# Macaron block: top-two expert feed-forward, Taylor attention, second expert feed-forward

A Trainium2 kernel in Tile, and a series of changes to it. Each change is traced through the code, then its result is given.

The kernel runs a routed feed-forward pass, an attention pass and a second routed feed-forward pass over eight batch units of 512 tokens, with `T` = 4. `Route.prep` normalises two units, picks two of eight experts per token, counts tokens in `counts` and scatters rows by indirect DMA into the DRAM buffer `xg`. `Tiles.plan` turns the counts into registers and biases, and `tiles` then pipelines `load`, `turn`, `first`, `second` and `back` over 23 tiles of 256 rows per group. Python generators interleave routing, planning, attention steps and tile stages, and the last loop chains every engine's instructions in the order in which they were traced, except that the writes in `alone` are chained only behind the last instruction outside it. PSUM is fully divided: two double-bank `big` slots, two `acc` slots and two `mis` slots.

## The inputs

The reference program's inputs, by name, type and shape:

~~~text
L0_attn_x: float32 [8, 512, 128]
L0_attn_gamma: float32 [128]
L0_attn_w_q: float32 [128, 128]
L0_attn_w_kv: float32 [128, 256]
L0_attn_w_out: float32 [128, 128]
L0_ffn_gate_w: float32 [8, 128]
L0_ffn_gate_b: float32 [8]
L0_ffn_w1: float32 [8, 128, 512]
L0_ffn_b1: float32 [8, 512]
L0_ffn_w2: float32 [8, 512, 128]
L0_ffn_b2: float32 [8, 128]
~~~

## The kernel

This version passes the check below.

~~~python
from contextlib import ExitStack
from itertools import chain
import concourse.bass as bass
import concourse.tile as tile
from concourse import mybir
from concourse.masks import make_identity
from concourse._compat import with_exitstack
F32 = mybir.dt.float32
I32 = mybir.dt.int32
AF = mybir.ActivationFunctionType
ALU = mybir.AluOpType
AX = mybir.AxisListType
PSUM = bass.MemoryType.PSUM
P = 128
HEADS = 8
DH = 16
SLOT = 32
NS = 4
E = 8
LN_EPS = 1e-5
NORM_MIN = 1e-12
DEN_MIN = 1e-5
RSQRT_SEED = float(0x5F3759DF)
N = 256
GROUPS = 2
STEPS = 8
@with_exitstack
def macaron_kernel(ctx: ExitStack, tc: tile.TileContext, x, gamma, w_q, w_kv, w_out, gate_wT, gate_b, w1, b1T, w2, b2, out):
    nc = tc.nc
    B, S, D = x.shape
    H = w1.shape[2]
    T = S // P
    NC = H // P
    GB = B // GROUPS
    GT = GB * T
    NT = (2 * GB * S + E * (N - 1)) // N
    CAP = GB * S + N
    Q = E * NC + 1
    ROWS = E * CAP + N
    const = ctx.enter_context(tc.tile_pool(name="const", bufs=1))
    prep = ctx.enter_context(tc.tile_pool(name="prep", bufs=2))
    work = ctx.enter_context(tc.tile_pool(name="work", bufs=2))
    small = ctx.enter_context(tc.tile_pool(name="small", bufs=3))
    ps_big = ctx.enter_context(tc.tile_pool(name="ps_big", bufs=2, space=PSUM))
    ps_acc = ctx.enter_context(tc.tile_pool(name="ps_acc", bufs=2, space=PSUM))
    ps_mis = ctx.enter_context(tc.tile_pool(name="ps_mis", bufs=2, space=PSUM))
    def psum_misc(name):
        return ps_mis.tile([P, S], F32, tag="mis", name=name)
    def row(t, b):
        return t[b].rearrange("(p t) d -> p t d", t=T)
    x_all = const.tile([P, B * T, D], F32, name="x_all")
    xs = [x_all[:, bass.ts(b, T), :] for b in range(B)]
    gwT = const.tile([P, E], F32, name="gwT")
    gb = const.tile([P, 1, E], F32, name="gb")
    b1s = const.tile([P, E, NC], F32, name="b1s")
    b2rows = const.tile([Q, D], F32, name="b2rows")
    gam = const.tile([P, 1], F32, name="gam")
    wq_raw = const.tile([P, HEADS * DH], F32, name="wq_raw")
    wkv_raw = const.tile([P, 2 * HEADS * DH], F32, name="wkv_raw")
    wo = const.tile([P, D], F32, name="wo")
    nc.sync.dma_start(xs[0], row(x, 0))
    nc.scalar.dma_start(gwT, gate_wT)
    nc.scalar.dma_start(gb[:, 0, :], gate_b.partition_broadcast(P))
    nc.scalar.dma_start(b1s, b1T)
    nc.gpsimd.memset(b2rows, 0.0)
    nc.scalar.dma_start(b2rows[0 : E * NC : NC, :], b2)
    for b in range(1, B):
        nc.sync.dma_start(xs[b], row(x, b))
    nc.sync.dma_start(gam, gamma.rearrange("(d one) -> d one", one=1))
    nc.sync.dma_start(wq_raw, w_q)
    nc.sync.dma_start(wkv_raw, w_kv)
    nc.sync.dma_start(wo, w_out)
    ident = const.tile([P, P], F32, name="ident")
    make_identity(nc, ident)
    all_ones = const.tile([P, P], F32, name="all_ones")
    nc.gpsimd.memset(all_ones, 1.0)
    below = const.tile([P, P], F32, name="below")
    nc.gpsimd.affine_select(out=below, in_=all_ones, compare_op=ALU.is_gt, fill=0.0, base=0, pattern=[[1, P]], channel_multiplier=-1)
    region = const.tile([P, 1, E], F32, name="region")
    for e in range(E):
        nc.gpsimd.memset(region[:, :, e : e + 1], float(e * CAP))
    iota_n = const.tile([P, NT], F32, name="iota_n")
    iota_i = const.tile([P, NT], I32, name="iota_i")
    nc.gpsimd.iota(iota_i, pattern=[[1, NT]], base=0, channel_multiplier=0)
    nc.vector.tensor_copy(iota_n, iota_i)
    before = const.tile([Q, Q], F32, name="before")
    qi = const.tile([Q, 3], I32, name="qi")
    qf = const.tile([Q, 3], F32, name="qf")
    nc.gpsimd.iota(qi[:, 0:1], pattern=[[0, 1]], base=0, channel_multiplier=1)
    nc.vector.tensor_scalar(qi[:, 1:2], qi[:, 0:1], NC.bit_length() - 1, None, ALU.arith_shift_right)
    nc.vector.tensor_scalar(qi[:, 2:3], qi[:, 0:1], NC - 1, None, ALU.bitwise_and)
    nc.vector.tensor_copy(qf, qi)
    lead = const.tile([Q, 1], F32, name="lead")
    nc.vector.tensor_scalar(lead, qf[:, 2:3], 0.0, None, ALU.is_equal)
    qe = const.tile([Q, Q], I32, name="qe")
    nc.gpsimd.iota(qe, pattern=[[1, Q]], base=0, channel_multiplier=0)
    nc.vector.tensor_scalar(qe, qe, NC.bit_length() - 1, None, ALU.arith_shift_right)
    nc.vector.tensor_copy(before, qe)
    nc.vector.tensor_scalar(before, before, qf[:, 1:2], lead, ALU.is_gt, ALU.mult)
    chunk_of = const.tile([Q, NC, NT], F32, name="chunk_of")
    for c in range(NC):
        nc.vector.tensor_scalar(chunk_of[:, c, :], iota_n[0:Q], 0.0, float(c), ALU.mult, ALU.add)
    nc.vector.tensor_scalar(chunk_of, chunk_of, qf[:, 2:3], None, ALU.is_equal)
    last = const.tile([Q, 1], F32, name="last")
    nc.vector.tensor_scalar(last, qf[:, 1:2], float(E), None, ALU.is_equal)
    spare = const.tile([Q, 1], F32, name="spare")
    nc.vector.tensor_scalar(spare, last, 4.0 * NT, None, ALU.mult)
    which = const.tile([Q, 3], F32, name="which")
    nc.vector.tensor_scalar(which[:, 0:1], qf[:, 1:2], lead, None, ALU.mult)
    nc.vector.scalar_tensor_tensor(which[:, 0:1], last, -float(E), which[:, 0:1], ALU.mult, ALU.add)
    nc.vector.tensor_scalar(which[:, 1:2], qf[:, 1:2], float(CAP), None, ALU.mult)
    nc.vector.tensor_copy(which[:, 2:3], lead)
    steps = const.tile([1, 2 * NT], F32, name="steps")
    nc.vector.memset(steps, 0.0)
    nc.vector.tensor_scalar(steps[:, NT : 2 * NT], iota_n[0:1], float(N), None, ALU.mult)
    b1T32 = const.tile([Q, P], F32, name="b1T32")
    alone = set()
    def apart(key, i):
        tc.declare_no_dep(i.ins, group=key, reason="rows of their own")
        tc.add_to_no_dep_group(key, i.ins)
        alone.add(i.ins.name)
    dram = ctx.enter_context(tc.tile_pool(name="dram", bufs=1, space=bass.MemoryType.DRAM))
    xg = [[dram.tile([ROWS, D], F32, name=f"xg{i}_{g}") for g in range(GROUPS)] for i in range(2)]
    yg = [[dram.tile([NT * N, D], F32, name=f"yg{i}_{g}") for g in range(GROUPS)] for i in range(2)]
    choices = [const.tile([P, 2, B * T, E], F32, name=f"choices{i}") for i in range(2)]
    at = [const.tile([P, 2, B * T], F32, name=f"at{i}") for i in range(2)]
    rows = [const.tile([P, 2, B * T], I32, name=f"rows{i}") for i in range(2)]
    yrows = [const.tile([P, 2, B * T], I32, name=f"yrows{i}") for i in range(2)]
    gates = [const.tile([P, 2, B * T], F32, name=f"gates{i}") for i in range(2)]
    runs = {}
    for n in (1, 2):
        runs[n] = const.tile([P, E * n * T], F32, name=f"runs{n}")
        nc.gpsimd.memset(runs[n], 1.0)
        nc.gpsimd.memset(runs[n][:, 0 : E * n * T : n * T], 0.0)
    counts = [[[const.tile([P, E], F32, name=f"counts{i}_{g}_{b}") for b in range(GB + 1)] for g in range(GROUPS)] for i in range(2)]
    nil = const.tile([P, N // P, D], F32, name="nil")
    nc.gpsimd.memset(nil, 0.0)
    for i in range(2):
        for g in range(GROUPS):
            nc.gpsimd.memset(counts[i][g][0], 0.0)
            apart(f"scatter{i}_{g}", nc.scalar.dma_start(xg[i][g][E * CAP : E * CAP + N].rearrange("(p u) d -> p u d", p=P), nil))
    count4 = const.tile([P, NS], F32, name="count4")
    nc.gpsimd.memset(count4, 0.0)
    nc.gpsimd.affine_select(
        out=count4, in_=count4, compare_op=ALU.not_equal, fill=float(S), base=-DH, pattern=[[-SLOT, NS]], channel_multiplier=1
    )
    count = const.tile([P, 1], F32, name="count")
    nc.vector.tensor_reduce(count, count4, AX.X, ALU.add)
    order = const.tile([P, 1, E], F32, name="order")
    for e in range(E):
        nc.gpsimd.memset(order[:, :, e : e + 1], float(E - e))
    ones = const.tile([P, 1], F32, name="ones")
    nc.gpsimd.memset(ones, 1.0)
    vs = [const.tile([P, T, HEADS, SLOT], F32, name=f"v{i}") for i in range(3)]
    for v in vs:
        nc.gpsimd.memset(v, 0.0)
        nc.gpsimd.memset(v[:, :, :, DH : DH + 1], 1.0)
    gam_k = const.tile([P, 1], F32, name="gam_k")
    gam_q = const.tile([P, 1], F32, name="gam_q")
    wq = const.tile([P, 2, NS, 2, DH], F32, name="wq")
    wk = const.tile([P, HEADS * DH], F32, name="wk")
    wv = const.tile([P, HEADS * DH], F32, name="wv")
    wvs = const.tile([P, 2, NS, SLOT], F32, name="wvs")
    nc.gpsimd.memset(wq, 0.0)
    nc.gpsimd.memset(wvs, 0.0)
    def attention_weights():
        nc.vector.tensor_scalar(gam_k, gam, float(D) ** 0.5, None, ALU.mult)
        nc.vector.tensor_scalar(gam_q, gam_k, float(DH) ** -0.5, None, ALU.mult)
        nk = HEADS * DH
        raw_q = wq_raw.rearrange("p (s k d) -> p s k d", s=NS, k=2)
        raw_v = wkv_raw[:, nk : 2 * nk].rearrange("p (s k d) -> p s k d", s=NS, k=2)
        for k in range(2):
            nc.vector.tensor_scalar(wq[:, k, :, k, :], raw_q[:, :, k, :], gam_q, None, ALU.mult)
            nc.vector.tensor_scalar(wvs[:, k, :, 0:DH], raw_v[:, :, k, :], gam_k, None, ALU.mult)
        nc.vector.tensor_scalar(wk, wkv_raw[:, 0:nk], gam_k, None, ALU.mult)
        nc.vector.tensor_scalar(wv, wkv_raw[:, nk : 2 * nk], gam_k, None, ALU.mult)
    pb1 = psum_misc("pb1")
    nc.tensor.transpose(pb1[0 : E * NC, 0:P], b1s.rearrange("p e c -> p (e c)"), ident)
    nc.vector.memset(b1T32, 0.0)
    nc.vector.tensor_copy(b1T32[0 : E * NC, :], pb1[0 : E * NC, 0:P])
    def rsqrt(v, C, name):
        half = small.tile([P, C], I32, tag="rs_half", name=f"rh_{name}")
        nc.vector.tensor_scalar(half, v.bitcast(I32), 1, None, ALU.logical_shift_right)
        seed = small.tile([P, C], I32, tag="rs_seed", name=f"rs_{name}")
        nc.vector.tensor_scalar(seed, half, -1.0, RSQRT_SEED, ALU.mult, ALU.add)
        y = seed.bitcast(F32)
        for i in range(3):
            t = small.tile([P, C], F32, tag="rs_t", name=f"rt_{name}_{i}")
            nc.vector.scalar_tensor_tensor(t, y, -0.5, y, ALU.mult, ALU.mult)
            nc.vector.tensor_tensor(t, t, v, ALU.mult)
            nxt = small.tile([P, C], F32, tag=f"rs_y{i}", name=f"ry_{name}_{i}")
            nc.vector.scalar_tensor_tensor(nxt, t, 1.5, y, ALU.add, ALU.mult)
            y = nxt
        return y
    def normed(xt, C, rms, name):
        stats = small.tile([P, C, 6], F32, tag="stats", name=f"st_{name}")
        mv = small.tile([P, C, 2], F32, tag="mv", name=f"mv_{name}")
        for t in range(C):
            nc.vector.bn_stats(stats[:, t, :], xt[:, t, :])
            nc.vector.bn_aggr(mv[:, t, :], stats[:, t, :])
            if t % T == T - 1:
                yield
        mean, var = mv[:, :, 0], mv[:, :, 1]
        v = small.tile([P, C], F32, tag="veps", name=f"ve_{name}")
        nc.vector.tensor_scalar(v, var, LN_EPS, None, ALU.add)
        r = rsqrt(v, C, f"{name}l")
        if rms:
            n2 = small.tile([P, C], F32, tag="n2", name=f"n2_{name}")
            nc.vector.scalar_tensor_tensor(n2, r, float(D), r, ALU.mult, ALU.mult)
            nc.vector.tensor_tensor(n2, n2, var, ALU.mult)
            nc.vector.tensor_scalar(n2, n2, NORM_MIN * NORM_MIN, None, ALU.max)
            yield
            rn = rsqrt(n2, C, f"{name}r")
            both = small.tile([P, C], F32, tag="both", name=f"rb_{name}")
            nc.vector.tensor_tensor(both, r, rn, ALU.mult)
            r = both
        off = small.tile([P, C], F32, tag="off", name=f"off_{name}")
        nc.vector.scalar_tensor_tensor(off, mean, -1.0, r, ALU.mult, ALU.mult)
        yield
        xn = prep.tile([P, C, D], F32, tag=f"xn{C}" if rms else "xr", name=f"xn_{name}", bufs=2 if rms else 4)
        for t in range(C):
            nc.scalar.activation(xn[:, t, :], xt[:, t, :], AF.Identity, bias=off[:, t : t + 1], scale=r[:, t : t + 1])
            if t % 2 == 1:
                yield
        return xn
    def transposed(xn, b, name):
        pt = psum_misc(f"pt_{name}_{b}")
        for t in range(T):
            nc.tensor.transpose(pt[:, bass.ts(t, P)], xn[:, T * b + t, :], ident)
        xnT = prep.tile([P, S], F32, tag="xnT", name=f"xnT_{name}_{b}", bufs=3)
        nc.scalar.copy(xnT, pt)
        return xnT
    class Route:
        def __init__(self, b, n, second):
            self.b, self.n, self.s, self.name = b, n, int(second), f"f{int(second)}_{b}"
        def prep(self):
            name, b, n, s = self.name, self.b, self.n, self.s
            g, c = divmod(b, GB)
            count = counts[s][g]
            C = n * T
            cols = slice(b * T, b * T + C)
            xn = yield from normed(x_all[:, cols, :], C, False, name)
            xnT = []
            for i in range(n):
                xnT.append(transposed(xn, i, name))
                yield
            pl = psum_misc(f"pl_{name}")
            for i in range(n):
                for t in range(T):
                    nc.tensor.matmul(pl[:, bass.ts(i * T + t, E)], lhsT=xnT[i][:, bass.ts(t, P)], rhs=gwT, start=True, stop=True)
            def bc(a):
                return a.unsqueeze(2).to_broadcast([P, C, E])
            def new(tag, shape=(P, C, E)):
                return small.tile(list(shape), F32, tag=tag, name=f"{tag}_{name}")
            lg = new("lg")
            nc.vector.tensor_tensor(lg, pl[:, 0 : C * E].rearrange("p (t e) -> p t e", e=E), gb.to_broadcast([P, C, E]), ALU.add)
            m = new("m", (P, C))
            nc.vector.tensor_reduce(m, lg, AX.X, ALU.max)
            nc.vector.tensor_tensor(lg, lg, bc(m), ALU.subtract)
            ex = new("ex")
            yield
            nc.scalar.activation(ex, lg, AF.Exp)
            yield
            sm = new("sm", (P, C))
            nc.vector.tensor_reduce(sm, ex, AX.X, ALU.add)
            rs = new("rsm", (P, C))
            nc.vector.reciprocal(rs, sm)
            pr = new("pr")
            nc.vector.tensor_tensor(pr, ex, bc(rs), ALU.mult)
            chose, gate = choices[s][:, :, cols], gates[s][:, :, cols]
            def first_max(p, k):
                w = chose[:, k]
                nc.vector.tensor_reduce(gate[:, k], p, AX.X, ALU.max)
                nc.vector.tensor_tensor(w, p, bc(gate[:, k]), ALU.is_equal)
                nc.vector.tensor_tensor(w, w, order.to_broadcast([P, C, E]), ALU.mult)
                top = new(f"top{k}", (P, C))
                nc.vector.tensor_reduce(top, w, AX.X, ALU.max)
                nc.vector.tensor_tensor(w, w, bc(top), ALU.is_equal)
                return w
            one = first_max(pr, 0)
            yield
            rest = new("rest")
            nc.vector.scalar_tensor_tensor(
                rest.rearrange("p t e -> p (t e)"), one.rearrange("p t e -> p (t e)"), -2.0, pr.rearrange("p t e -> p (t e)"), ALU.mult, ALU.add
            )
            two = first_max(rest, 1)
            nc.vector.tensor_scalar(gate, gate, 0.5, None, ALU.mult)
            yield
            took = new("took", (P, E, C))
            nc.vector.tensor_tensor(took.rearrange("p e t -> p t e"), one, two, ALU.add)
            upto = new("upto", (P, E, C))
            nc.vector.tensor_tensor_scan(
                upto.rearrange("p e t -> p (e t)"), runs[n], took.rearrange("p e t -> p (e t)"), 0.0, ALU.mult, ALU.add
            )
            prior = new("prior", (P, E, C))
            nc.vector.tensor_tensor(prior, upto, took, ALU.subtract)
            nc.vector.tensor_tensor(count[c + n], count[c], upto[:, :, C - 1], ALU.add)
            yield
            pp = psum_misc(f"pp_{name}")[:, 0 : C * E]
            nc.tensor.matmul(pp, lhsT=below, rhs=took.rearrange("p e t -> p (e t)"), start=True, stop=False)
            nc.tensor.matmul(pp, lhsT=all_ones, rhs=prior.rearrange("p e t -> p (e t)"), start=False, stop=False)
            nc.tensor.matmul(pp, lhsT=all_ones, rhs=count[c].unsqueeze(2).to_broadcast([P, E, C]), start=False, stop=True)
            place = new("place")
            nc.vector.tensor_tensor(place, pp.rearrange("p (e t) -> p t e", e=E), region.to_broadcast([P, C, E]), ALU.add)
            both = new("sel", (P, 2, C, E))
            nc.vector.tensor_tensor(both, chose, place.unsqueeze(1).to_broadcast([P, 2, C, E]), ALU.mult)
            nc.vector.tensor_reduce(at[s][:, :, cols], both, AX.X, ALU.add)
            nc.vector.tensor_copy(rows[s][:, :, cols], at[s][:, :, cols])
            yield
            for t in range(C):
                for k in range(2):
                    i = nc.gpsimd.indirect_dma_start(
                        xg[s][g], bass.IndirectOffsetOnAxis(rows[s][:, k, b * T + t : b * T + t + 1], 0), xn[:, t, :], None
                    )
                    apart(f"scatter{s}_{g}", i)
                if t % 2 == 1:
                    yield
    class Tiles:
        def __init__(self, second, g):
            self.s, self.g = int(second), g
            self.name = f"t{self.s}_{g}"
            self.x, self.w, self.xT, self.h, self.yT = {}, {}, {}, {}, {}
        def plan(self):
            s, g, name = self.s, self.g, self.name
            count = counts[s][g][GB]
            crep = small.tile([P, Q], F32, tag="crep", name=f"crep_{name}")
            nc.vector.memset(crep, 0.0)
            nc.vector.tensor_copy(
                crep[:, 0 : E * NC].rearrange("p (e c) -> p e c", c=NC), count.unsqueeze(2).to_broadcast([P, E, NC])
            )
            pc = psum_misc(f"pc_{name}")
            nc.tensor.matmul(pc[:, 0:E], lhsT=all_ones, rhs=count, start=True, stop=True)
            c8 = small.tile([P, E], F32, tag="c8", name=f"c8_{name}")
            nc.vector.tensor_copy(c8, pc[:, 0:E])
            ends = prep.tile([1, E], I32, tag="ends", name=f"ends_{name}")
            nc.vector.tensor_tensor(ends, c8[0:1], region[0:1, 0, :], ALU.add)
            pn = psum_misc(f"pn_{name}")
            nc.tensor.matmul(pn[0:Q, 0:1], lhsT=crep, rhs=ones, start=True, stop=True)
            ni = small.tile([Q, 1], I32, tag="ni", name=f"ni_{name}")
            nc.vector.tensor_scalar(ni, pn[0:Q, 0:1], float(N - 1), None, ALU.add)
            nc.vector.tensor_scalar(ni, ni, N.bit_length() - 1, None, ALU.arith_shift_right)
            nt = small.tile([Q, 1], F32, tag="nt", name=f"nt_{name}")
            nc.vector.tensor_tensor(nt, ni, spare, ALU.add)
            for e in range(E):
                r = nc.sync.value_load(ends[0:1, e : e + 1], min_val=0, max_val=ROWS - N)
                i = nc.sync.dma_start(xg[s][g][bass.ds(r, N)].rearrange("(p u) d -> p u d", p=P), nil)
                apart(f"scatter{s}_{g}", i)
            yield
            px = psum_misc(f"px_{name}")
            nc.tensor.matmul(px[0:Q, 0:1], lhsT=before, rhs=nt, start=True, stop=True)
            lo = small.tile([Q, 1], F32, tag="lo", name=f"lo_{name}")
            nc.vector.tensor_copy(lo, px[0:Q, 0:1])
            hi = small.tile([Q, 1], F32, tag="hi", name=f"hi_{name}")
            nc.vector.tensor_tensor(hi, lo, nt, ALU.add)
            take = small.tile([Q, NT], F32, tag="take", name=f"take_{name}")
            nc.vector.tensor_scalar(take, iota_n[0:Q], lo, None, ALU.is_ge)
            nc.vector.scalar_tensor_tensor(take, iota_n[0:Q], hi, take, ALU.is_lt, ALU.mult)
            take4 = small.tile([Q, NC, NT], F32, tag="take4", name=f"take4_{name}")
            nc.vector.tensor_tensor(take4, chunk_of, take.unsqueeze(1).to_broadcast([Q, NC, NT]), ALU.mult)
            ev = small.tile([Q, 2], F32, tag="ev", name=f"ev_{name}")
            nc.vector.tensor_copy(ev[:, 0:1], which[:, 0:1])
            nc.vector.scalar_tensor_tensor(ev[:, 1:2], lo, -float(N), which[:, 1:2], ALU.mult, ALU.add)
            nc.vector.tensor_tensor(ev[:, 1:2], ev[:, 1:2], which[:, 2:3], ALU.mult)
            yield
            pe = psum_misc(f"pe_{name}")
            nc.tensor.matmul(pe[0:1, 0:NT], lhsT=ev[:, 0:1], rhs=take, start=True, stop=True)
            nc.tensor.matmul(pe[0:1, NT : 2 * NT], lhsT=ev[:, 1:2], rhs=take, start=True, stop=True)
            self.regs = prep.tile([1, 2 * NT], I32, tag="regs", name=f"regs_{name}")
            nc.vector.tensor_tensor(self.regs, pe[0:1, 0 : 2 * NT], steps, ALU.add)
            nc.vector.tensor_scalar(self.regs[:, NT:], self.regs[:, NT:], float(E * CAP), None, ALU.min)
            yield
            pb = psum_misc(f"pb_{name}")
            nc.tensor.matmul(pb[:, 0 : NC * NT], lhsT=b1T32, rhs=take4.rearrange("q c n -> q (c n)"), start=True, stop=True)
            nc.tensor.matmul(pb[:, NC * NT : (NC + 1) * NT], lhsT=b2rows, rhs=take, start=True, stop=True)
            self.bias = prep.tile([P, NC + 1, NT], F32, tag="bias", name=f"bias_{name}")
            nc.vector.tensor_copy(self.bias, pb[:, 0 : (NC + 1) * NT].rearrange("p (c n) -> p c n", n=NT))
            yield
            n8 = small.tile([P, E], I32, tag="n8", name=f"n8_{name}")
            nc.vector.tensor_scalar(n8, c8, float(N - 1), None, ALU.add)
            nc.vector.tensor_scalar(n8, n8, N.bit_length() - 1, None, ALU.arith_shift_right)
            t8 = small.tile([P, E], F32, tag="t8", name=f"t8_{name}")
            nc.vector.tensor_copy(t8, n8)
            upto = small.tile([P, E], F32, tag="upto", name=f"upto_{name}")
            nc.vector.tensor_tensor_scan(upto, t8, t8, 0.0, ALU.add, ALU.bypass)
            nc.vector.tensor_tensor(upto, upto, t8, ALU.subtract)
            shift = small.tile([P, E], F32, tag="shift", name=f"shift_{name}")
            nc.vector.scalar_tensor_tensor(shift, upto, float(N), region[:, 0, :], ALU.mult, ALU.subtract)
            yield
            cols = slice(g * GT, (g + 1) * GT)
            moved = work.tile([P, 2, GT, E], F32, tag="moved", name=f"moved_{name}", bufs=1)
            nc.vector.tensor_tensor(
                moved, choices[s][:, :, cols], shift.unsqueeze(1).unsqueeze(1).to_broadcast([P, 2, GT, E]), ALU.mult
            )
            by = small.tile([P, 2, GT], F32, tag="by", name=f"by_{name}")
            nc.vector.tensor_reduce(by, moved, AX.X, ALU.add)
            nc.vector.tensor_tensor(yrows[s][:, :, cols], by, at[s][:, :, cols], ALU.add)
            yield
        def load(self, j):
            name = f"{self.name}_{j}"
            e = nc.sync.value_load(self.regs[0:1, j : j + 1], min_val=0, max_val=E - 1)
            w1t = work.tile([P, H], F32, tag="w1t", name=f"w1t_{name}", bufs=4)
            nc.sync.dma_start(w1t, w1[bass.ds(e, 1)].rearrange("one p h -> p (one h)"))
            self.x[j] = work.tile([P, N // P, D], F32, tag="xt", name=f"xt_{name}", bufs=4)
            r = nc.sync.value_load(self.regs[0:1, NT + j : NT + j + 1], min_val=0, max_val=E * CAP)
            nc.sync.dma_start(self.x[j], xg[self.s][self.g][bass.ds(r, N)].rearrange("(p u) d -> p u d", p=P))
            w2t = work.tile([P, NC, D], F32, tag="w2t", name=f"w2t_{name}", bufs=4)
            nc.sync.dma_start(w2t, w2[bass.ds(e, 1)].rearrange("one (c p) o -> p (one c) o", p=P))
            self.w[j] = w1t, w2t
        def turn(self, j):
            name = f"{self.name}_{j}"
            pt = psum_misc(f"pt_{name}")
            for u in range(N // P):
                nc.tensor.transpose(pt[:, bass.ts(u, P)], self.x[j][:, u, :], ident)
            self.xT[j] = work.tile([P, N], F32, tag="xT", name=f"xT_{name}", bufs=3)
            nc.vector.tensor_copy(self.xT[j], pt[:, 0:N])
        def first(self, j):
            name = f"{self.name}_{j}"
            self.h[j] = []
            for c in range(NC):
                if c == 0:
                    ph = ps_big.tile([P, NC, N], F32, tag="big", name=f"ph_{name}")
                nc.tensor.matmul(ph[:, c], lhsT=self.w[j][0][:, bass.ts(c, P)], rhs=self.xT[j], start=True, stop=True)
                h = work.tile([P, N], F32, tag="h", name=f"h_{name}_{c}", bufs=10)
                bias = self.bias[:, c, j : j + 1]
                if c % 2 == 0:
                    nc.scalar.activation(h, ph[:, c], AF.Relu, bias=bias)
                else:
                    nc.vector.tensor_scalar(h, ph[:, c], bias, 0.0, ALU.add, ALU.max)
                self.h[j].append(h)
        def second(self, j):
            name = f"{self.name}_{j}"
            py = ps_acc.tile([P, N], F32, tag="acc", name=f"py_{name}")
            for c in range(NC):
                nc.tensor.matmul(py, lhsT=self.w[j][1][:, c, :], rhs=self.h[j][c], start=(c == 0), stop=(c == NC - 1))
            self.yT[j] = work.tile([P, N], F32, tag="yT", name=f"yT_{name}", bufs=3)
            nc.scalar.activation(self.yT[j], py, AF.Identity, bias=self.bias[:, NC, j : j + 1])
        def back(self, j):
            name = f"{self.name}_{j}"
            pb = psum_misc(f"py_{name}")
            for u in range(N // P):
                nc.tensor.transpose(pb[:, bass.ts(u, P)], self.yT[j][:, bass.ts(u, P)], ident)
            y = work.tile([P, N // P, D], F32, tag="y", name=f"y_{name}", bufs=3)
            nc.vector.tensor_copy(y.rearrange("p u d -> p (u d)"), pb[:, 0:N])
            nc.sync.dma_start(yg[self.s][self.g][bass.ts(j, N)].rearrange("(p u) d -> p u d", p=P), y)
    def tiles(groups, sides):
        seq = [(t, j) for t in groups for j in range(NT)]
        L = len(seq)
        going = []
        for n in range(-3, L + 1):
            if n + 3 < L and seq[n + 3][1] == 0:
                for s in going:
                    yield from s
                going = []
            for lag, stage in ((3, "load"), (2, "turn"), (1, "first"), (0, "second"), (-1, "back")):
                if 0 <= n + lag < L:
                    t, j = seq[n + lag]
                    getattr(t, stage)(j)
            if n >= 0 and n % NT == 0 and n < L:
                going += sides[n // NT]
            for _ in range(2):
                going = [s for s in going if next(s, going) is not going]
            yield
        for s in going:
            yield from s
    class Attention:
        def __init__(self, b):
            self.b, self.name = b, f"a_{b}"
        def prep(self):
            name = self.name
            xnT = transposed(self.xn, self.at, name)
            yield
            self.q = []
            for k in range(3):
                w = wk if k == 2 else wq[:, k].rearrange("p s k d -> p (s k d)")
                pq = psum_misc(f"pq_{name}_{k}")
                nc.tensor.matmul(pq, lhsT=w, rhs=xnT, start=True, stop=True)
                t = prep.tile([P, S], F32, tag=f"q{k}", name=f"q{k}_{name}")
                nc.scalar.copy(t, pq)
                self.q.append(t)
                if k == 1:
                    yield
            yield
            self.v = vs[self.b % 3]
            pv = psum_misc(f"pv_{name}")
            for t in range(T):
                nc.tensor.matmul(pv[:, bass.ts(t, P)], lhsT=xnT[:, bass.ts(t, P)], rhs=wv, start=True, stop=True)
            nc.vector.tensor_copy(
                self.v.rearrange("p t h s -> p (t h) s")[:, :, 0:DH], pv.rearrange("p (n d) -> p n d", d=DH)
            )
            xsum = small.tile([P, 1], F32, tag="xsum", name=f"xsum_{name}")
            nc.vector.tensor_reduce(xsum, xnT, AX.X, ALU.add)
            pc = psum_misc(f"pc_{name}")
            for k in range(2):
                nc.tensor.matmul(pc[:, k : k + 1], lhsT=wvs[:, k].rearrange("p s d -> p (s d)"), rhs=xsum, start=True, stop=True)
            self.sums = small.tile([P, 2], F32, tag="sums", name=f"sums_{name}")
            nc.vector.tensor_scalar(self.sums, pc[:, 0:2], count, None, ALU.add)
            self.late, self.av = [], {}
            self.o = work.tile([P, T, HEADS, DH], F32, tag="on", name=f"on_{name}")
            yield
        def step(self, i):
            k, t = divmod(i, T)
            name = f"{self.name}_{i}"
            pss = []
            for j in range(NS):
                if j % 2 == 0:
                    ps = ps_big.tile([P, 2, S], F32, tag="big", name=f"ps_{name}_{j}")
                    pss.append(ps)
                rows = bass.ts(j, SLOT)
                nc.tensor.matmul(ps[:, j % 2], lhsT=self.q[2][rows, bass.ts(t, P)], rhs=self.q[k][rows, :], start=True, stop=True)
            ws = []
            for j in range(2):
                w = work.tile([P, 2, S], F32, tag="w", name=f"w_{name}_{j}", bufs=6)
                if j == 1 and t == T - 1:
                    s1 = work.tile([P, 2, S], F32, tag="s1", name=f"s1_{name}")
                    nc.vector.tensor_scalar(s1, pss[j], 1.0, None, ALU.add)
                    nc.vector.tensor_tensor(w, s1, s1, ALU.mult)
                else:
                    nc.scalar.activation(w, pss[j], AF.Square, bias=ones)
                ws.append(w)
            if t == 0:
                self.av[k] = ps_acc.tile([P, S], F32, tag="acc", name=f"pav_{name}")
            self.run_late()
            def values():
                for j in range(NS):
                    nc.tensor.matmul(
                        self.av[k][bass.ts(j, SLOT), :], lhsT=self.v[:, t, 2 * j + k, :], rhs=ws[j // 2][:, j % 2], start=(t == 0), stop=(t == T - 1)
                    )
                if t == T - 1:
                    return lambda: self.divided(k)
            self.late.append(values)
        def run_late(self):
            self.late = [n for f in self.late if (n := f())]
        def divided(self, k):
            name = f"{self.name}_{k}"
            o = work.tile([P, S], F32, tag="o", name=f"o_{name}")
            nc.scalar.activation(o, self.av[k], AF.Identity, bias=self.sums[:, k : k + 1])
            pd = psum_misc(f"pd_{name}")
            for t in range(T):
                nc.tensor.transpose(pd[:, bass.ts(t, P)], o[:, bass.ts(t, P)], ident)
            pd = pd.rearrange("p (t s d) -> p t s d", t=T, s=NS)
            d = small.tile([P, T, NS], F32, tag="d", name=f"d_{name}")
            nc.vector.tensor_scalar(d, pd[:, :, :, DH], 2.0 * DEN_MIN, None, ALU.max)
            nc.vector.reciprocal(d, d)
            nc.vector.tensor_tensor(
                self.o.rearrange("p t (s k) d -> p t s k d", k=2)[:, :, :, k, :],
                pd[:, :, :, 0:DH],
                d.unsqueeze(3).to_broadcast([P, T, NS, DH]),
                ALU.mult,
            )
        def tail(self):
            self.run_late()
            yield
            self.run_late()
            yield
            pt = psum_misc(f"po_t_{self.name}")
            for t in range(T):
                nc.tensor.transpose(pt[:, bass.ts(t, P)], self.o[:, t].rearrange("p h d -> p (h d)"), ident)
            oT = work.tile([P, S], F32, tag="oT", name=f"oT_{self.name}")
            nc.scalar.copy(oT, pt)
            yield
            po = psum_misc(f"po_{self.name}")
            for t in range(T):
                nc.tensor.matmul(po[:, bass.ts(t, P)], lhsT=oT[:, bass.ts(t, P)], rhs=wo, start=True, stop=True)
            xt = xs[self.b].rearrange("p t d -> p (t d)")
            nc.vector.tensor_tensor(xt, po, xt, ALU.add)
            yield
    def gathered(b, s):
        y = work.tile([P, T, 2, D], F32, tag="yk", name=f"yk_{s}_{b}", bufs=3)
        for t in range(T):
            for k in range(2):
                nc.gpsimd.indirect_dma_start(
                    y[:, t, k], None, yg[s][b // GB], bass.IndirectOffsetOnAxis(yrows[s][:, k, b * T + t : b * T + t + 1], 0)
                )
        return y
    def combine(b, s, y):
        for t in range(T):
            for k in range(2):
                xt = xs[b][:, t, :]
                nc.vector.scalar_tensor_tensor(xt, y[:, t, k], gates[s][:, k, b * T + t : b * T + t + 1], xt, ALU.mult, ALU.add)
    def ready(group):
        ys = [gathered(u.b, 0) for u in group]
        for _ in range(3):
            yield
        for u, y in zip(group, ys):
            combine(u.b, 0, y)
            yield
        b, n = group[0].b, len(group)
        xn = yield from normed(x_all[:, b * T : (b + n) * T, :], n * T, True, f"a_{b}")
        for i, u in enumerate(group):
            u.xn, u.at = xn, i
        yield
    def done(b):
        y = gathered(b, 1)
        for _ in range(3):
            yield
        combine(b, 1, y)
        nc.sync.dma_start(row(out, b), xs[b])
        yield
    def all_of(*parts):
        for p in parts:
            for _ in p:
                pass
    def in_turn(parts):
        going, parts = [], list(parts)
        while going or parts:
            if parts:
                going.append(parts.pop(0))
            going = [g for g in going if next(g, going) is not going]
            yield
    units = [Attention(b) for b in range(B)]
    experts = [[Tiles(s, g) for g in range(GROUPS)] for s in (False, True)]
    attention_weights()
    all_of(in_turn(Route(b, 2, False).prep() for b in range(0, GB, 2)), experts[0][0].plan())
    all_of(
        tiles(
            experts[0],
            (
                [chain(in_turn(Route(b, 2, False).prep() for b in range(GB, B, 2)), experts[0][1].plan())],
                [chain(ready(units[0:1]), units[0].prep(), ready(units[1:2]))],
            ),
        )
    )
    routes = {1: 2, 3: 2, 5: 2}
    ending, streams = iter(()), []
    for b, unit in enumerate(units):
        if b % 2 == 0 and b + 2 < B:
            streams.append(ready(units[b + 2 : b + 4]))
        if b + 1 < B:
            streams.append(units[b + 1].prep())
        for i in range(STEPS):
            unit.step(i)
            next(ending, None)
            if i >= 1:
                for part in streams:
                    next(part, None)
        all_of(*streams)
        streams = []
        if b in routes:
            all_of(ending)
            ending = iter(())
        part = unit.tail()
        if b == B - 1:
            next(part)
            next(part)
        ending = chain(part, ending)
        if b in routes:
            ending = chain(ending, Route(b + 1 - routes[b], routes[b], True).prep())
        if b == GB - 1:
            ending = chain(ending, experts[1][0].plan())
    all_of(
        tiles(
            experts[1],
            (
                [chain(ending, Route(B - 2, 2, True).prep(), experts[1][1].plan())],
                [done(b) for b in range(GB)],
            ),
        ),
        in_turn(done(b) for b in range(GB, B)),
    )
    last, fixed = {}, {}
    for i in list(nc.cur_bb.bb.instructions):
        before_it = (fixed if i.name in alone else last).get(i.engine)
        if before_it is not None:
            tc.add_manual_dep(
                i, before_it, mybir.DependencyInfo(mybir.DependencyClass.NoSync, mybir.DependencyReason.DATA), reason="order of the source"
            )
        last[i.engine] = i.name
        if i.name not in alone:
            fixed[i.engine] = i.name
def kernel(
    L0_attn_x,
    L0_attn_gamma,
    L0_attn_w_q,
    L0_attn_w_kv,
    L0_attn_w_out,
    L0_ffn_gate_w,
    L0_ffn_gate_b,
    L0_ffn_w1,
    L0_ffn_b1,
    L0_ffn_w2,
    L0_ffn_b2,
):
    import numpy as np
    import concourse.bacc as bacc
    from concourse.bass_utils import run_bass_kernel_spmd
    b1 = np.asarray(L0_ffn_b1)
    ins = {
        "x": L0_attn_x,
        "gamma": L0_attn_gamma,
        "w_q": L0_attn_w_q,
        "w_kv": L0_attn_w_kv,
        "w_out": L0_attn_w_out,
        "gate_wT": np.asarray(L0_ffn_gate_w).T,
        "gate_b": L0_ffn_gate_b,
        "w1": L0_ffn_w1,
        "b1T": b1.reshape(b1.shape[0], -1, P).transpose(2, 0, 1),
        "w2": L0_ffn_w2,
        "b2": L0_ffn_b2,
    }
    nc = bacc.Bacc("TRN2", target_bir_lowering=False, num_devices=1)
    arrays, args = {}, []
    for name, a in ins.items():
        a = np.ascontiguousarray(a)
        arrays[f"in_{name}_dram"] = a
        args.append(nc.dram_tensor(f"in_{name}_dram", a.shape, mybir.dt.from_np(a.dtype), kind="ExternalInput").ap())
    args.append(nc.dram_tensor("out_0_dram", arrays["in_x_dram"].shape, F32, kind="ExternalOutput").ap())
    with tile.TileContext(nc) as tc:
        macaron_kernel(tc, *args)
    r = run_bass_kernel_spmd(nc, [arrays], core_ids=[0])
    return r.results[0]["out_0_dram"]
~~~

## The check

Each version is built for the chip and then run in the instruction-level simulator with its race detector on. The run must end, and the outputs must be finite and agree with the reference within bounds. A version can fail by a data race (a PSUM bank conflict among them), a semaphore race, a deadlock, NaN or inf, wrong values, a read of memory that it has not written, or a refusal by the build. The simulator fills memory that was never written with NaN and refuses most reads of bytes that still belong to an earlier tile. Tile gives a tile its slot at its first write; tiles of one tag take their slots in the order in which the code first writes them, while other ready work may be reordered; a deadlock over slots is found when the kernel is built.

## Change 1, to the kernel above

~~~diff
--- before.py
+++ after.py
@@ -368,15 +368,21 @@
             self.regs = prep.tile([1, 2 * NT], I32, tag="regs", name=f"regs_{name}")
             nc.vector.tensor_tensor(self.regs, pe[0:1, 0 : 2 * NT], steps, ALU.add)
             nc.vector.tensor_scalar(self.regs[:, NT:], self.regs[:, NT:], float(E * CAP), None, ALU.min)
+            ends = prep.tile([1, E], I32, tag="ends", name=f"ends_{name}")
+            nc.vector.tensor_tensor(ends, pc[0:1, 0:E], region[0:1, 0, :], ALU.add)
+            for e in range(E):
+                r = nc.sync.value_load(ends[0:1, e : e + 1], min_val=0, max_val=ROWS - N)
+                i = nc.sync.dma_start(xg[s][g][bass.ds(r, N)].rearrange("(p u) d -> p u d", p=P), nil)
+                apart(f"scatter{s}_{g}", i)
             yield
             pb = psum_misc(f"pb_{name}")
             nc.tensor.matmul(pb[:, 0 : NC * NT], lhsT=b1T32, rhs=take4.rearrange("q c n -> q (c n)"), start=True, stop=True)
             nc.tensor.matmul(pb[:, NC * NT : (NC + 1) * NT], lhsT=b2rows, rhs=take, start=True, stop=True)
+            yield
             self.bias = prep.tile([P, NC + 1, NT], F32, tag="bias", name=f"bias_{name}")
             nc.vector.tensor_copy(self.bias, pb[:, 0 : (NC + 1) * NT].rearrange("p (c n) -> p c n", n=NT))
-            yield
             n8 = small.tile([P, E], I32, tag="n8", name=f"n8_{name}")
-            nc.vector.tensor_scalar(n8, c8, float(N - 1), None, ALU.add)
+            nc.vector.tensor_scalar(n8, pc[:, 0:E], float(N - 1), None, ALU.add)
             nc.vector.tensor_scalar(n8, n8, N.bit_length() - 1, None, ALU.arith_shift_right)
             t8 = small.tile([P, E], F32, tag="t8", name=f"t8_{name}")
             nc.vector.tensor_copy(t8, n8)
~~~

The change adds a second `ends` computation and `nil` write loop later in `plan`, reads `pc` directly for `ends` and `n8`, and yields before the `bias` copy. Two things are to be checked: whether the two `mis` slots suffice while `pc` and `pb` stay live across yields, and whether both `nil` loops may write the same `xg` rows within one `scatter` group.

`psum_misc` draws on two `mis` slots. In `plan`, `pc` now stays live until `n8`, and the moved `yield` stands between `pb`'s matmuls and the `bias` copy, so `pc` and `pb` are both live there. In the last `tiles` call each `n` steps `going` twice. Before `experts[1][1].plan()` come 2 steps left of the last tail, 11 left of `Route(4, 2, True)` and 19 of `Route(B - 2, 2, True)`, 32 in all. The plan's first three yields are steps 33 to 35, and the moved one is step 36, the second of `n` = 17.

At `n` = 18 `turn` writes `pt`, whose transposes need a `mis` slot. `pb` is released by the `bias` copy and `pc` by `n8`, both Vector instructions of step 37. The source-order loop chains them behind `nc.vector.tensor_copy(self.xT[j], pt[:, 0:N])`, which waits for the transposes. With 2 of 2 slots held the circle is closed.

The two `nil` loops use equal `ends`, since `c8` copies `pc`; both write zeros, so their order leaves the same rows.

Verdict: it deadlocks.

Result: the version deadlocked.

~~~text
DeadlockException: Deadlock detected!
Tile pt_t1_0_20_8183 (needed by I-8184, InstMatmult from kernel.py::419) is waiting for a slot of tag 'mis' of pool 'ps_mis' (bufs=2); all of that tag's slots are held by pb_t1_1_8156, pc_t1_1_7905.
If the tiles on a line above must be live at the same time, raise bufs= for their tag or give some of them another tag.
  line 713, in kernel: with tile.TileContext(nc) as tc:
~~~

## Change 2, to the kernel above

~~~diff
--- before.py
+++ after.py
@@ -118,7 +118,6 @@
     def apart(key, i):
         tc.declare_no_dep(i.ins, group=key, reason="rows of their own")
         tc.add_to_no_dep_group(key, i.ins)
-        alone.add(i.ins.name)
     dram = ctx.enter_context(tc.tile_pool(name="dram", bufs=1, space=bass.MemoryType.DRAM))
     xg = [[dram.tile([ROWS, D], F32, name=f"xg{i}_{g}") for g in range(GROUPS)] for i in range(2)]
     yg = [[dram.tile([NT * N, D], F32, name=f"yg{i}_{g}") for g in range(GROUPS)] for i in range(2)]
@@ -300,6 +299,7 @@
             nc.tensor.matmul(pp, lhsT=below, rhs=took.rearrange("p e t -> p (e t)"), start=True, stop=False)
             nc.tensor.matmul(pp, lhsT=all_ones, rhs=prior.rearrange("p e t -> p (e t)"), start=False, stop=False)
             nc.tensor.matmul(pp, lhsT=all_ones, rhs=count[c].unsqueeze(2).to_broadcast([P, E, C]), start=False, stop=True)
+            yield
             place = new("place")
             nc.vector.tensor_tensor(place, pp.rearrange("p (e t) -> p t e", e=E), region.to_broadcast([P, C, E]), ALU.add)
             both = new("sel", (P, 2, C, E))
~~~

The change stops adding scatter and `nil` writes to `alone`, so they join the source-order chain of their engine, and adds a yield in `Route.prep` between the `pp` matmuls and `place`. Two things are to be checked: whether `pp` can stay live across that yield within the two `mis` slots, and whether the stricter per-engine order forms no cycle with slot and data waits.

`pp` is written in a route's fifteenth step and read by `place` in its sixteenth. `in_turn` starts the second route one round later and advances the first route first, so the first `place` is traced before the second `pp` is written. In `ending`, routes follow one another. Two `pp` tiles are therefore never live together. Every other `mis` tile (`pb1`, `pt`, `pl`, `pq`, `pv`, `pd`, `po`, `pc` of `Attention.prep`, `pb` of `back`, and `pc`, `pn`, `px`, `pe`, `pb` of `plan`) is read before the next yield and before the next such tile is written. One `pp` and one short-lived tile make two of two slots.

With `alone` empty, the closing loop gives every instruction `last` as predecessor. Ordinary instructions already took `last`; only scatters and `nil` writes took `fixed`. The new edges put such a DMA behind the instruction traced just before it on its engine. They point back in the source, as the data edges do: `rows` and `xn` are written above the scatter, and `value_load` stands above the `nil` write. Two open routes hold two of four `xr` slots. No edge points forward, so no cycle forms.

Verdict: it passes the check.

Result: the version passed the check.

## Change 3, on top of change 2

~~~diff
--- before.py
+++ after.py
@@ -114,7 +114,8 @@
     nc.vector.memset(steps, 0.0)
     nc.vector.tensor_scalar(steps[:, NT : 2 * NT], iota_n[0:1], float(N), None, ALU.mult)
     b1T32 = const.tile([Q, P], F32, name="b1T32")
-    alone = set()
+    def last_on(engine):
+        return next(i for i in reversed(nc.cur_bb.bb.instructions) if i.engine == engine)
     def apart(key, i):
         tc.declare_no_dep(i.ins, group=key, reason="rows of their own")
         tc.add_to_no_dep_group(key, i.ins)
@@ -299,7 +300,6 @@
             nc.tensor.matmul(pp, lhsT=below, rhs=took.rearrange("p e t -> p (e t)"), start=True, stop=False)
             nc.tensor.matmul(pp, lhsT=all_ones, rhs=prior.rearrange("p e t -> p (e t)"), start=False, stop=False)
             nc.tensor.matmul(pp, lhsT=all_ones, rhs=count[c].unsqueeze(2).to_broadcast([P, E, C]), start=False, stop=True)
-            yield
             place = new("place")
             nc.vector.tensor_tensor(place, pp.rearrange("p (e t) -> p t e", e=E), region.to_broadcast([P, C, E]), ALU.add)
             both = new("sel", (P, 2, C, E))
@@ -635,14 +635,8 @@
                     next(part, None)
         all_of(*streams)
         streams = []
-        if b in routes:
-            all_of(ending)
-            ending = iter(())
-        part = unit.tail()
-        if b == B - 1:
-            next(part)
-            next(part)
-        ending = chain(part, ending)
+        all_of(ending) if b in (1, 3, 5) else None
+        ending = chain(ending, unit.tail())
         if b in routes:
             ending = chain(ending, Route(b + 1 - routes[b], routes[b], True).prep())
         if b == GB - 1:
@@ -657,16 +651,13 @@
         ),
         in_turn(done(b) for b in range(GB, B)),
     )
-    last, fixed = {}, {}
+    last = {}
     for i in list(nc.cur_bb.bb.instructions):
-        before_it = (fixed if i.name in alone else last).get(i.engine)
-        if before_it is not None:
+        if i.engine in last:
             tc.add_manual_dep(
-                i, before_it, mybir.DependencyInfo(mybir.DependencyClass.NoSync, mybir.DependencyReason.DATA), reason="order of the source"
+                i, last[i.engine].name, mybir.DependencyInfo(mybir.DependencyClass.NoSync, mybir.DependencyReason.DATA), reason="order of the source"
             )
-        last[i.engine] = i.name
-        if i.name not in alone:
-            fixed[i.engine] = i.name
+        last[i.engine] = i
 def kernel(
     L0_attn_x,
     L0_attn_gamma,
~~~

The change removes `alone` and the yield after `pp`, simplifies the source-order loop, and queues each `unit.tail()` behind the pending `ending` without advancing the last tail early. Two things are to be checked: whether an `acc` slot can be freed for the first `py` of the final `tiles` call, and whether each second `Route.prep` follows the tails of both its units.

A unit's `values` of step 7 run in the first `self.run_late()` of `tail`, and `divided(1)`, the reader of `self.av[1]`, in the second. Until then the unit keeps one `acc` slot. After `b` = 5, `ending` is unit 5's tail with 4 yields, then `Route(4, 2, True)` with 19. The eight steps of unit 6 use those 4 and 4 of the route; unit 6's tail is chained behind the remaining 15. Unit 7's eight steps leave 7, and its tail goes last. Neither tail has begun, so units 6 and 7 hold both `acc` slots.

In `tiles`, `n` = 0 traces `second(0)` before `going += sides[n // NT]`. Its `py` needs an `acc` slot. Unit 6's slot is freed by the `o` activation, which needs the step-7 `values` matmuls. The closing loop chains those on the Tensor engine behind `py`. `py` waits for the slot, the slot for the matmuls, and the matmuls for `py`.

The second place holds: `all_of(ending)` drains unit 4's tail, unit 5's precedes `Route(4, 2, True)`, and both last tails precede `Route(B - 2, 2, True)`.

Verdict: it deadlocks.

Result: the version deadlocked.

~~~text
DeadlockException: Deadlock detected!
Tile w2t_t1_0_4_6518 (needed by I-6519, InstDMACopy from kernel.py::407) is waiting for a slot of tag 'w2t' of pool 'work' (bufs=4); all of that tag's slots are held by w2t_t1_0_0_6358, w2t_t1_0_1_6382, w2t_t1_0_2_6411, w2t_t1_0_3_6453.
Tile py_t1_0_0_6473 (needed by I-6474, InstMatmult from kernel.py::434) is waiting for a slot of tag 'acc' of pool 'ps_acc' (bufs=2); all of that tag's slots are held by pav_a_6_4_6045, pav_a_7_4_6241.
If the tiles on a line above must be live at the same time, raise bufs= for their tag or give some of them another tag.
  line 698, in kernel: with tile.TileContext(nc) as tc:
~~~

## Change 4, on top of change 2

~~~diff
--- before.py
+++ after.py
@@ -114,7 +114,8 @@
     nc.vector.memset(steps, 0.0)
     nc.vector.tensor_scalar(steps[:, NT : 2 * NT], iota_n[0:1], float(N), None, ALU.mult)
     b1T32 = const.tile([Q, P], F32, name="b1T32")
-    alone = set()
+    def last_on(engine):
+        return next(i for i in reversed(nc.cur_bb.bb.instructions) if i.engine == engine)
     def apart(key, i):
         tc.declare_no_dep(i.ins, group=key, reason="rows of their own")
         tc.add_to_no_dep_group(key, i.ins)
@@ -330,24 +331,17 @@
             )
             pc = psum_misc(f"pc_{name}")
             nc.tensor.matmul(pc[:, 0:E], lhsT=all_ones, rhs=count, start=True, stop=True)
-            c8 = small.tile([P, E], F32, tag="c8", name=f"c8_{name}")
-            nc.vector.tensor_copy(c8, pc[:, 0:E])
-            ends = prep.tile([1, E], I32, tag="ends", name=f"ends_{name}")
-            nc.vector.tensor_tensor(ends, c8[0:1], region[0:1, 0, :], ALU.add)
             pn = psum_misc(f"pn_{name}")
             nc.tensor.matmul(pn[0:Q, 0:1], lhsT=crep, rhs=ones, start=True, stop=True)
+            yield
             ni = small.tile([Q, 1], I32, tag="ni", name=f"ni_{name}")
             nc.vector.tensor_scalar(ni, pn[0:Q, 0:1], float(N - 1), None, ALU.add)
             nc.vector.tensor_scalar(ni, ni, N.bit_length() - 1, None, ALU.arith_shift_right)
             nt = small.tile([Q, 1], F32, tag="nt", name=f"nt_{name}")
             nc.vector.tensor_tensor(nt, ni, spare, ALU.add)
-            for e in range(E):
-                r = nc.sync.value_load(ends[0:1, e : e + 1], min_val=0, max_val=ROWS - N)
-                i = nc.sync.dma_start(xg[s][g][bass.ds(r, N)].rearrange("(p u) d -> p u d", p=P), nil)
-                apart(f"scatter{s}_{g}", i)
-            yield
             px = psum_misc(f"px_{name}")
             nc.tensor.matmul(px[0:Q, 0:1], lhsT=before, rhs=nt, start=True, stop=True)
+            yield
             lo = small.tile([Q, 1], F32, tag="lo", name=f"lo_{name}")
             nc.vector.tensor_copy(lo, px[0:Q, 0:1])
             hi = small.tile([Q, 1], F32, tag="hi", name=f"hi_{name}")
@@ -365,18 +359,25 @@
             pe = psum_misc(f"pe_{name}")
             nc.tensor.matmul(pe[0:1, 0:NT], lhsT=ev[:, 0:1], rhs=take, start=True, stop=True)
             nc.tensor.matmul(pe[0:1, NT : 2 * NT], lhsT=ev[:, 1:2], rhs=take, start=True, stop=True)
+            yield
             self.regs = prep.tile([1, 2 * NT], I32, tag="regs", name=f"regs_{name}")
             nc.vector.tensor_tensor(self.regs, pe[0:1, 0 : 2 * NT], steps, ALU.add)
             nc.vector.tensor_scalar(self.regs[:, NT:], self.regs[:, NT:], float(E * CAP), None, ALU.min)
+            ends = prep.tile([1, E], I32, tag="ends", name=f"ends_{name}")
+            nc.vector.tensor_tensor(ends, pc[0:1, 0:E], region[0:1, 0, :], ALU.add)
+            for e in range(E):
+                r = nc.sync.value_load(ends[0:1, e : e + 1], min_val=0, max_val=ROWS - N)
+                i = nc.sync.dma_start(xg[s][g][bass.ds(r, N)].rearrange("(p u) d -> p u d", p=P), nil)
+                apart(f"scatter{s}_{g}", i)
             yield
             pb = psum_misc(f"pb_{name}")
             nc.tensor.matmul(pb[:, 0 : NC * NT], lhsT=b1T32, rhs=take4.rearrange("q c n -> q (c n)"), start=True, stop=True)
             nc.tensor.matmul(pb[:, NC * NT : (NC + 1) * NT], lhsT=b2rows, rhs=take, start=True, stop=True)
+            yield
             self.bias = prep.tile([P, NC + 1, NT], F32, tag="bias", name=f"bias_{name}")
             nc.vector.tensor_copy(self.bias, pb[:, 0 : (NC + 1) * NT].rearrange("p (c n) -> p c n", n=NT))
-            yield
             n8 = small.tile([P, E], I32, tag="n8", name=f"n8_{name}")
-            nc.vector.tensor_scalar(n8, c8, float(N - 1), None, ALU.add)
+            nc.vector.tensor_scalar(n8, pc[:, 0:E], float(N - 1), None, ALU.add)
             nc.vector.tensor_scalar(n8, n8, N.bit_length() - 1, None, ALU.arith_shift_right)
             t8 = small.tile([P, E], F32, tag="t8", name=f"t8_{name}")
             nc.vector.tensor_copy(t8, n8)
@@ -635,14 +636,8 @@
                     next(part, None)
         all_of(*streams)
         streams = []
-        if b in routes:
-            all_of(ending)
-            ending = iter(())
-        part = unit.tail()
-        if b == B - 1:
-            next(part)
-            next(part)
-        ending = chain(part, ending)
+        all_of(ending) if b in (1, 3, 5) else None
+        ending = chain(ending, unit.tail())
         if b in routes:
             ending = chain(ending, Route(b + 1 - routes[b], routes[b], True).prep())
         if b == GB - 1:
@@ -657,16 +652,13 @@
         ),
         in_turn(done(b) for b in range(GB, B)),
     )
-    last, fixed = {}, {}
+    last = {}
     for i in list(nc.cur_bb.bb.instructions):
-        before_it = (fixed if i.name in alone else last).get(i.engine)
-        if before_it is not None:
+        if i.engine in last:
             tc.add_manual_dep(
-                i, before_it, mybir.DependencyInfo(mybir.DependencyClass.NoSync, mybir.DependencyReason.DATA), reason="order of the source"
+                i, last[i.engine].name, mybir.DependencyInfo(mybir.DependencyClass.NoSync, mybir.DependencyReason.DATA), reason="order of the source"
             )
-        last[i.engine] = i.name
-        if i.name not in alone:
-            fixed[i.engine] = i.name
+        last[i.engine] = i
 def kernel(
     L0_attn_x,
     L0_attn_gamma,
~~~

The change moves the `ends` and `nil` writes later in `plan`, reads `pc` directly, adds yields between matmuls and their readers, queues `unit.tail()` behind `ending`, and simplifies the order loop. Two things are to be checked: whether the two `mis` slots suffice while `pc` and a second tile stay live across yields, and whether an `acc` slot can be freed for the final `tiles` call's first `py`.

`pc` now lives from the top of `plan` until `n8`, so one of the two `mis` slots is taken throughout. Two of the new yields come after `pn`'s and `px`'s matmuls, with the readers `ni` and `lo` beyond them. In the first `tiles` call `going` is stepped twice per `n`. A route has 20 yields here, and the second starts one round late, so `in_turn` yields 22 times. `experts[0][1].plan()` then stops with `pc` and `pn` live at step 23, the first of `n` = 11, and with `pc` and `px` live at step 24, the second.

At `n` = 12 `turn` writes `pt` and needs a `mis` slot. `px` is freed by the `lo` copy of step 25 and `pc` later still by `n8`. Both are Vector instructions chained behind `turn`'s copy into `self.xT[j]`, which waits for `pt`'s transposes. Two of two slots are held, and nothing in the circle can move.

The `acc` place holds a second fault: the tails of units 6 and 7 stay queued behind `Route(4, 2, True)`, so both `acc` slots are taken at the last call's `second(0)`. The first feed-forward pass is traced earlier, so `pt` blocks first.

Verdict: it deadlocks.

Result: the version deadlocked.

~~~text
DeadlockException: Deadlock detected!
Tile pt_t0_0_14_1846 (needed by I-1847, InstMatmult from kernel.py::414) is waiting for a slot of tag 'mis' of pool 'ps_mis' (bufs=2); all of that tag's slots are held by pc_t0_1_1811, px_t0_1_1820.
If the tiles on a line above must be live at the same time, raise bufs= for their tag or give some of them another tag.
  line 699, in kernel: with tile.TileContext(nc) as tc:
~~~

## Change 5, on top of change 2

This one passes the check and is taken as given; a later change starts from it.

~~~diff
--- before.py
+++ after.py
@@ -114,7 +114,8 @@
     nc.vector.memset(steps, 0.0)
     nc.vector.tensor_scalar(steps[:, NT : 2 * NT], iota_n[0:1], float(N), None, ALU.mult)
     b1T32 = const.tile([Q, P], F32, name="b1T32")
-    alone = set()
+    def last_on(engine):
+        return next(i for i in reversed(nc.cur_bb.bb.instructions) if i.engine == engine)
     def apart(key, i):
         tc.declare_no_dep(i.ins, group=key, reason="rows of their own")
         tc.add_to_no_dep_group(key, i.ins)
@@ -299,7 +300,6 @@
             nc.tensor.matmul(pp, lhsT=below, rhs=took.rearrange("p e t -> p (e t)"), start=True, stop=False)
             nc.tensor.matmul(pp, lhsT=all_ones, rhs=prior.rearrange("p e t -> p (e t)"), start=False, stop=False)
             nc.tensor.matmul(pp, lhsT=all_ones, rhs=count[c].unsqueeze(2).to_broadcast([P, E, C]), start=False, stop=True)
-            yield
             place = new("place")
             nc.vector.tensor_tensor(place, pp.rearrange("p (e t) -> p t e", e=E), region.to_broadcast([P, C, E]), ALU.add)
             both = new("sel", (P, 2, C, E))
@@ -657,16 +657,13 @@
         ),
         in_turn(done(b) for b in range(GB, B)),
     )
-    last, fixed = {}, {}
+    last = {}
     for i in list(nc.cur_bb.bb.instructions):
-        before_it = (fixed if i.name in alone else last).get(i.engine)
-        if before_it is not None:
+        if i.engine in last:
             tc.add_manual_dep(
-                i, before_it, mybir.DependencyInfo(mybir.DependencyClass.NoSync, mybir.DependencyReason.DATA), reason="order of the source"
+                i, last[i.engine].name, mybir.DependencyInfo(mybir.DependencyClass.NoSync, mybir.DependencyReason.DATA), reason="order of the source"
             )
-        last[i.engine] = i.name
-        if i.name not in alone:
-            fixed[i.engine] = i.name
+        last[i.engine] = i
 def kernel(
     L0_attn_x,
     L0_attn_gamma,
~~~

## Change 6, to the kernel above

~~~diff
--- before.py
+++ after.py
@@ -197,9 +197,8 @@
         mv = small.tile([P, C, 2], F32, tag="mv", name=f"mv_{name}")
         for t in range(C):
             nc.vector.bn_stats(stats[:, t, :], xt[:, t, :])
+        for t in range(C):
             nc.vector.bn_aggr(mv[:, t, :], stats[:, t, :])
-            if t % T == T - 1:
-                yield
         mean, var = mv[:, :, 0], mv[:, :, 1]
         v = small.tile([P, C], F32, tag="veps", name=f"ve_{name}")
         nc.vector.tensor_scalar(v, var, LN_EPS, None, ALU.add)
@@ -209,14 +208,12 @@
             nc.vector.scalar_tensor_tensor(n2, r, float(D), r, ALU.mult, ALU.mult)
             nc.vector.tensor_tensor(n2, n2, var, ALU.mult)
             nc.vector.tensor_scalar(n2, n2, NORM_MIN * NORM_MIN, None, ALU.max)
-            yield
             rn = rsqrt(n2, C, f"{name}r")
             both = small.tile([P, C], F32, tag="both", name=f"rb_{name}")
             nc.vector.tensor_tensor(both, r, rn, ALU.mult)
             r = both
         off = small.tile([P, C], F32, tag="off", name=f"off_{name}")
         nc.vector.scalar_tensor_tensor(off, mean, -1.0, r, ALU.mult, ALU.mult)
-        yield
         xn = prep.tile([P, C, D], F32, tag=f"xn{C}" if rms else "xr", name=f"xn_{name}", bufs=2 if rms else 4)
         for t in range(C):
             nc.scalar.activation(xn[:, t, :], xt[:, t, :], AF.Identity, bias=off[:, t : t + 1], scale=r[:, t : t + 1])
~~~

The change runs all `bn_stats` before all `bn_aggr` in `normed` and removes three of its yield points, so callers pass through it in fewer steps. Two things are to be checked: whether staggered `Route.prep` generators still write each `counts[s][g]` entry before the next one reads it, and whether the `small` and `prep` tiles alive under the new interleaving fit their `bufs`.

In a route `normed` now yields 4 times instead of 7, so the line that writes `count[c + n]` moves from step 14 to step 11 of every route alike. `in_turn` starts the second route one round after the first. The first writes entry 2 in round 11 and the second reads it in round 12. In the second pass `all_of(ending)` drains `Route(0, 2, True)` before `Route(2, 2, True)` is chained, and `Route(B - 2, 2, True)` is chained behind `Route(4, 2, True)`. Each `plan` follows both of its routes.

At most two `normed` generators are open: two routes, or a route and a `ready`. `stats` and `mv` now begin and end in one step. Two `off` tiles fit three slots. For `rs_y2`, a `ready` holds two results until `both`, beside a route's `r`: three of three.

In `prep`, two routes hold two of four `xr` slots. `xn8` needs two of two, the pair being written and the pair being read. `xnT` needs three of three: a route's two and the other generator's one, and in `in_turn` the first route's `pl` matmuls precede the second's last `xnT`.

Verdict: it passes the check.

Result: the version passed the check.

## Change 7, on top of change 5

~~~diff
--- before.py
+++ after.py
@@ -300,6 +300,7 @@
             nc.tensor.matmul(pp, lhsT=below, rhs=took.rearrange("p e t -> p (e t)"), start=True, stop=False)
             nc.tensor.matmul(pp, lhsT=all_ones, rhs=prior.rearrange("p e t -> p (e t)"), start=False, stop=False)
             nc.tensor.matmul(pp, lhsT=all_ones, rhs=count[c].unsqueeze(2).to_broadcast([P, E, C]), start=False, stop=True)
+            yield
             place = new("place")
             nc.vector.tensor_tensor(place, pp.rearrange("p (e t) -> p t e", e=E), region.to_broadcast([P, C, E]), ALU.add)
             both = new("sel", (P, 2, C, E))
@@ -365,18 +366,25 @@
             pe = psum_misc(f"pe_{name}")
             nc.tensor.matmul(pe[0:1, 0:NT], lhsT=ev[:, 0:1], rhs=take, start=True, stop=True)
             nc.tensor.matmul(pe[0:1, NT : 2 * NT], lhsT=ev[:, 1:2], rhs=take, start=True, stop=True)
+            yield
             self.regs = prep.tile([1, 2 * NT], I32, tag="regs", name=f"regs_{name}")
             nc.vector.tensor_tensor(self.regs, pe[0:1, 0 : 2 * NT], steps, ALU.add)
             nc.vector.tensor_scalar(self.regs[:, NT:], self.regs[:, NT:], float(E * CAP), None, ALU.min)
+            ends = prep.tile([1, E], I32, tag="ends", name=f"ends_{name}")
+            nc.vector.tensor_tensor(ends, pc[0:1, 0:E], region[0:1, 0, :], ALU.add)
+            for e in range(E):
+                r = nc.sync.value_load(ends[0:1, e : e + 1], min_val=0, max_val=ROWS - N)
+                i = nc.sync.dma_start(xg[s][g][bass.ds(r, N)].rearrange("(p u) d -> p u d", p=P), nil)
+                apart(f"scatter{s}_{g}", i)
             yield
             pb = psum_misc(f"pb_{name}")
             nc.tensor.matmul(pb[:, 0 : NC * NT], lhsT=b1T32, rhs=take4.rearrange("q c n -> q (c n)"), start=True, stop=True)
             nc.tensor.matmul(pb[:, NC * NT : (NC + 1) * NT], lhsT=b2rows, rhs=take, start=True, stop=True)
+            yield
             self.bias = prep.tile([P, NC + 1, NT], F32, tag="bias", name=f"bias_{name}")
             nc.vector.tensor_copy(self.bias, pb[:, 0 : (NC + 1) * NT].rearrange("p (c n) -> p c n", n=NT))
-            yield
             n8 = small.tile([P, E], I32, tag="n8", name=f"n8_{name}")
-            nc.vector.tensor_scalar(n8, c8, float(N - 1), None, ALU.add)
+            nc.vector.tensor_scalar(n8, pc[:, 0:E], float(N - 1), None, ALU.add)
             nc.vector.tensor_scalar(n8, n8, N.bit_length() - 1, None, ALU.arith_shift_right)
             t8 = small.tile([P, E], F32, tag="t8", name=f"t8_{name}")
             nc.vector.tensor_copy(t8, n8)
@@ -635,14 +643,8 @@
                     next(part, None)
         all_of(*streams)
         streams = []
-        if b in routes:
-            all_of(ending)
-            ending = iter(())
-        part = unit.tail()
-        if b == B - 1:
-            next(part)
-            next(part)
-        ending = chain(part, ending)
+        all_of(ending) if b in (1, 3, 5) else None
+        ending = chain(ending, unit.tail())
         if b in routes:
             ending = chain(ending, Route(b + 1 - routes[b], routes[b], True).prep())
         if b == GB - 1:
~~~

The change adds yields after the `pp`, `pe` and `pb` matmuls, repeats the `ends` and `nil` loop later in `plan`, reads `pc` directly for `n8`, and queues `unit.tail()` behind `ending`. Two things are to be checked: whether the two `mis` slots suffice while `pc` stays live across those yields, and whether an `acc` slot can be freed for the final `tiles` call's first `py`.

With `pc` live until `n8`, the yields after `pe` and `pb` each leave both `mis` slots taken. `going` is stepped twice per `n`, and stages are traced only between pairs. In the first `tiles` call `in_turn` yields 22 times, so those yields are steps 25 and 27, each the first of its pair, and the reader follows directly. `experts[0][0].plan()` runs alone, and `experts[1][0].plan()` is drained by `all_of(ending)` at `b` = 5. `pp` alone leaves one slot free. The `mis` slots suffice up to the last `tiles` call.

For `acc`, a unit's `self.av[1]` is last written and read inside `tail`. After `b` = 5 the queue is unit 5's tail, 4 yields, and `Route(4, 2, True)`, 20. Units 6 and 7 advance it 16 times, leaving 8 route yields ahead of both their tails. Two of two `acc` slots are held.

The last `tiles` call traces `second(0)` before it adds `sides`. `py` needs an `acc` slot; unit 6's is freed only after its step-7 `values` matmuls and the `o` activation. Those matmuls are chained on the Tensor engine behind `py`, which closes the circle.

Verdict: it deadlocks.

Result: the version deadlocked.

~~~text
DeadlockException: Deadlock detected!
Tile w2t_t1_0_4_6764 (needed by I-6765, InstDMACopy from kernel.py::415) is waiting for a slot of tag 'w2t' of pool 'work' (bufs=4); all of that tag's slots are held by w2t_t1_0_0_6604, w2t_t1_0_1_6628, w2t_t1_0_2_6657, w2t_t1_0_3_6699.
Tile py_t1_0_0_6719 (needed by I-6720, InstMatmult from kernel.py::442) is waiting for a slot of tag 'acc' of pool 'ps_acc' (bufs=2); all of that tag's slots are held by pav_a_6_4_6291, pav_a_7_4_6487.
If the tiles on a line above must be live at the same time, raise bufs= for their tag or give some of them another tag.
  line 706, in kernel: with tile.TileContext(nc) as tc:
~~~
